# A change to a kernel

A Trainium2 kernel in raw Bass. Each change is traced through the code before it is run; then its result is given, and at the end why.

## The inputs

From the reference program:

~~~python
kernel_name = 'mk_decoder_preln_d1_seqx_r8_495d3c'
~~~

The reference program's inputs, by name, type and shape:

~~~text
x: float32 [4, 256, 256]
ctx_512: float32 [4, 256, 64]
L0_attn_Wqkv: float32 [768, 256]
L0_attn_Wout: float32 [256, 256]
L0_xattn_Wq: float32 [64, 64]
L0_xattn_Wk: float32 [64, 64]
L0_xattn_gamma_raw: float32 []
L0_ffn_gate_w: float32 [256, 64]
L0_ffn_bias: float32 [64]
L0_ffn_w_gate: float32 [64, 256, 96]
L0_ffn_w_up: float32 [64, 256, 96]
L0_ffn_w_down: float32 [64, 96, 256]
L0_ffn_ws_gate: float32 [256, 96]
L0_ffn_ws_up: float32 [256, 96]
L0_ffn_ws_down: float32 [96, 256]
~~~

## The kernel

This version passes the check below. Parts that the changes do not touch are left out, as marked.

~~~python
from contextlib import ExitStack
import numpy as np
import concourse.bass as bass
from concourse import mybir
F32 = mybir.dt.float32
BF16 = mybir.dt.bfloat16
I32 = mybir.dt.int32
ALU = mybir.AluOpType
ACT = mybir.ActivationFunctionType
AX = mybir.AxisListType.X
P = 128
B, S, E = 4, 256, 256
T = B * S
NT = T // P
TPB = S // P
H, D = 16, 16
# ... lines 17 to 19 left out
NE, KE, FF = 64, 6, 96
NG, KG = 8, 4
CAP = 2 * (2 * 128 * KE // NE)
CP = 64
SCALE = 2.5
NP = NE // 2
EPG = 8
PPG = EPG // 2
NSM = NE // EPG
GROUPS = ((0, 2), (2, 4), (4, 6), (6, 8))
NG2 = len(GROUPS)
RA = 8
RP = 22
ROW = 3 * E // 2
SLOTS = NE * CAP
FAR = 16384
NX = 4
# ... lines 37 to 43 stand in the diff
TERMS_K = (0, 1, 2, 0, 1, 0)
# ... lines 45 to 57 stand in the diff
AREAS = {"gen": [], "proj": [], "unit": [], "out": []}
USES = {"A1b": ("gen", "xnT"), "A1d": ("gen", "v"), "D1a": ("gen", "aT"), "D1d": ("gen", "onT"), "D1e": ("gen", "att"),
        "D3a": ("gen", "x3T"), "D3b": ("gen", "lg"), "X0": ("proj", "QT"), "X1": ("proj", "KT"), "A1c": ("proj", "qk"), "D1b": ("proj", "otok"),
        "P": ("gen", "pos")}
NORMS = []
for _st, _b in STEPS:
    if _st in USES:
        AREAS[USES[_st][0]].append((USES[_st][1], _b))
    NORMS += {"A1a": [("ln1", _b)], "D1e": [("ln2", _b)], "D2": [("ln3", _b)]}.get(_st, [])
    if _st == "X2":
        AREAS["unit"] += [("sim", 0), ("sim", 1)]
    if _st == "MT" and _b >= 1:
        AREAS["gen"] += [("mT", _b - 1)]
        AREAS["out"] += [(0, _b - 1), (1, _b - 1)]
# ... lines 72 to 80 stand in the diff
    return AREAS[area].index(name)
def decoder_kernel(nc, x, cosT, sinT, ctxT, wxT, wqkvT, woT, gamma, gate_w, bias, w_gu, w_dn, ws_gu, ws_dn, out):
    slot_dram = nc.dram_tensor("slot_rows", [SLOTS, ROW], F32, kind="Internal").ap()
    z_dram = nc.dram_tensor("expert_rows", [T * 8, E], F32, kind="Internal").ap()
    with ExitStack() as ctx:
# ... lines 86 to 89 left out
        def sem(name):
            return ctx.enter_context(nc.semaphore(name))
        res = sb("res", [P, NT, E])
        rows = sb("rows", [P, NT, ROW])
        x3 = rows[:, :, 0:E]
        meta = rows[:, :, E:ROW].rearrange("p t (e v) -> p t e v", v=2)
# ... lines 96 to 98 left out
        ring_dn = sb("ring_dn", [P, RA, 2, E])
        identf = sb("identf", [P, P])
        identb = sb("identb", [P, P], BF16)
        tri = sb("tri", [P, P], BF16)
        ones = sb("ones", [P, P], BF16)
# ... lines 104 to 114 left out
        gam = sb("gam", [P, 4])
# ... lines 116 to 121 left out
        ARENA = 31744
        arena = sb("arena", [P, ARENA])
        at = {"attention": 0, "moe": 0}
        def cut(phase, *shape, dt=F32):
            n = int(np.prod(shape))
            words = n if dt != BF16 else (n + 1) // 2
            a = arena[:, at[phase]:at[phase] + words]
            at[phase] += words
            if dt != F32:
                a = a.bitcast(dt)
            names = "abcde"[:len(shape)]
            if len(shape) > 1:
                a = a.rearrange(f"p ({' '.join(names)}) -> p {' '.join(names)}",
                                **{k: v for k, v in zip(names[1:], shape[1:])})
            return a
# ... lines 137 to 149 left out
        wo = cut(AT, 2, E)
# ... lines 151 to 162 left out
        otok = cut(AT, TPB, E)
        onT = cut(AT, 2, S)
        rec = cut(AT, TPB, H)
        mix = otok
        best = cut(AT, 2, 8)
        ctxs = prob[:, 0, :]
        wx = prob[:, 1, 0:2 * P].rearrange("p (a b) -> p a b", a=2)
# ... lines 170 to 176 stand in the diff
        hi2, lo2, ta2, tb2 = (cut(MO, NT * NG, 2) for _ in range(4))
        hi3, lo3, ta3, tb3 = (cut(MO, NT * NG, 1) for _ in range(4))
        gsum = cut(MO, NT, 12)
        gtop = cut(MO, NT, 8)
# ... lines 181 to 183 left out
        cand = cut(MO, NT, NE + 2)
        etop = cut(MO, NT, 8)
        epick = cut(MO, NT, 8)
        eout = cut(MO, NT, NE + 2)
        selb = cut(MO, 2 * NT - 1, NE, dt=BF16)
        wsel = cut(MO, NT, NE)
        wsum = cut(MO, NT)
        kept = cut(MO, NT, NE)
        goal = cut(MO, NT, NE)
        rank = cut(MO, NT, NE)
# ... lines 194 to 196 left out
        xg = arena[:, 0:NX * PPG * ROW].rearrange("p (x q w) -> p x q w", x=NX, q=PPG)
# ... lines 198 to 211 left out
        zin = cut(MO, NZ, KE, E)
        fin = cut(MO, NZ, E)
        unit = pb("unit", [P, 2, 1024])
        proj = pb("proj", [P, 1024])
        gen = pb("gen", [P, 512])
        outp = pb("outp", [P, 512])
        genb = gen[:, :].bitcast(BF16)
        x_in = [sem(f"x_in{b}") for b in range(B)]
        ctx_in, gamma_in, rope_in, wqkv_in, wo_in, moe_in = (sem(n) for n in ("ctx_in", "gamma_in", "rope_in", "wqkv_in", "wo_in", "moe_in"))
        stack_in = [sem(f"stack_in{b}") for b in range(B)]
        blank_out = sem("blank_out")
        placed = [sem(f"placed{k}") for k in range(KE)]
        z_zeroed = sem("z_zeroed")
        ring_in = [sem(f"ring_in{i}") for i in range(RP)]
        slots_in = [sem(f"slots_in{i}") for i in range(NX)]
        scattered = [sem(f"scattered{i}") for i in range(NY)]
        z_in = [sem(f"z_in{i}") for i in range(NZ)]
        out_done = [sem(f"out_done{i}") for i in range(NZ)]
        dve_step, act_step, pool_step = sem("dve_step"), sem("act_step"), sem("pool_step")
        full = {a: sem(f"{a}_full") for a in AREAS}
        free = {"gen": sem("gen_free"), "proj": sem("proj_free"), "out": sem("out_free"),
# ... lines 233 to 252 stand in the diff
            n = nth(area, name)
            if area == "unit":
                eng.wait_ge(free["unit"][n % 2], n // 2 + 1)
            else:
                eng.wait_ge(free[area], n + 1)
        def unit_free(name):
            return free["unit"][nth("unit", name) % 2]
# ... lines 260 to 264 left out
                return ring[:, s].rearrange("p e c g f -> p e c (g f)")
            return ring2[:, s - RA, 0:8 * FF].rearrange("p (e c n) -> p e c n", e=2, c=2)
        def down_weights(p):
            s = p % RP
            return ring_dn[:, s] if s < RA else ring2[:, s - RA, 8 * FF:].rearrange("p (e n) -> p e n", e=2)
        def probs_at(key):
            return prob[:, T_UNITS.index(key), :]
        block = ctx.enter_context(nc.Block())
        @block.sync
        def _(sp):
            xv = x.rearrange("(t p) e -> p t e", p=P)
            sp.dma_start(ctxs[0:DC, :], ctxT).then_inc(ctx_in, 16)
            sp.dma_start(wx[0:DC, :, 0:DC], wxT.rearrange("a k n -> k a n")).then_inc(ctx_in, 16)
            sp.dma_start(res[:, 0:TPB, :], xv[:, 0:TPB, :]).then_inc(x_in[0], 16)
            sp.dma_start(wqkv, wqkvT.rearrange("(c p) n -> p c n", p=P)).then_inc(wqkv_in, 16)
            sp.dma_start(cosb, cosT).then_inc(rope_in, 16)
            sp.dma_start(sinb, sinT).then_inc(rope_in, 16)
            sp.dma_start(gam[:, 0:1], gamma.to_broadcast((P, 1))).then_inc(gamma_in, 16)
            for b in range(1, B):
                sp.dma_start(res[:, TPB * b:TPB * b + TPB, :], xv[:, TPB * b:TPB * b + TPB, :]).then_inc(x_in[b], 16)
            sp.dma_start(wo, woT.rearrange("(c p) n -> p c n", p=P)).then_inc(wo_in, 16)
            sp.dma_start(gatew[:, :, :], gate_w.rearrange("(c p) n -> p c n", p=P)).then_inc(moe_in, 16)
            sp.dma_start(wsgu[:, :, :], ws_gu.rearrange("(c p) n -> p c n", p=P)).then_inc(moe_in, 16)
            sp.dma_start(wsdn[:, :], ws_dn).then_inc(moe_in, 16)
            sp.dma_start(biasb[:, :], bias.to_broadcast((P, NE))).then_inc(moe_in, 16)
            def ring_fill(p):
                sp.dma_start(gate_up_weights(p).rearrange("p e c n -> p (e c n)"), w_gu[p]).then_inc(ring_in[p % RP], 16)
                sp.dma_start(down_weights(p)[0:FF].rearrange("p e n -> p (e n)"), w_dn[p]).then_inc(ring_in[p % RP], 16)
            def stack(b, j):
                sp.wait_ge((part0, part1, part2)[j], b + 1)
                for a, dst, terms in ((0, qst, TERMS_Q), (1, kst, TERMS_K)):
                    src = parts[b % 2][:, j, 2 * a:2 * a + 2, :].rearrange("p c s -> p (c s)")
                    for n, term in enumerate(terms):
                        if term == j:
                            to = dst[b % 3][n * D:(n + 1) * D].rearrange("p (g c) s -> p g (c s)", c=2)
                            sp.dma_start(to, src).then_inc(stack_in[b], 16)
            later = {("A2d", 1): range(0, 1), ("A2d", 2): range(1, RA - 6), ("D3a", 1): range(RA - 6, RA + 5), ("D3a", 3): range(RA + 5, RP)}
            for stage, b in STEPS:
                if stage == "A2d":
                    if b >= 3:
                        filled(sp, "unit", (T_UNITS[-1], b - 3))
                    for j in range(3):
                        stack(b, j)
                    if b == B - 1:
                        sp.wait_ge(zero_ready, 1)
                        sp.dma_start(slot_dram.rearrange("(a p) w -> p a w", p=P), blank[:, :].unsqueeze(1).broadcast_to((P, SLOTS // P, ROW))).then_inc(blank_out, 16)
                        zv = z_dram.rearrange("(t p k) n -> t p k n", p=P, k=8)
                        for t in range(NT):
                            sp.dma_start(zv[t, :, 0:KE, :], zero[:, :].unsqueeze(1).broadcast_to((P, KE, E))).then_inc(z_zeroed, 16)
                if (stage, b) == ("D3a", 1):
                    filled(sp, "unit", (T_UNITS[-1], 2))
                    sp.wait_ge(adj_row, B)
                if (stage, b) == ("D3a", B - 1):
                    filled(sp, "gen", ("att", B - 1))
                for p in later.get((stage, b), ()):
                    ring_fill(p)
            def slots(g):
# ... lines 322 to 330 stand in the diff
                slots(g)
            for p in range(NP):
                if p % PPG == PPG - 1 and p // PPG + NX < NSM:
                    slots(p // PPG + NX)
                if p + RP < NP:
                    sp.wait_ge(y_full, p + 1)
                    ring_fill(p + RP)
            for s in range(NY):
                sp.wait_ge(scattered[s], 16 * (NP // NY))
            zv = z_dram.rearrange("(t p k) n -> t p k n", p=P, k=8)
            ov = out.rearrange("(t p) e -> t p e", p=P)
            def rows_in(i):
                t, cols = PIECES[i]
                sp.dma_start(zin[:, i % NZ, :, cols], zv[t, :, 0:KE, cols]).then_inc(z_in[i % NZ], 16)
# ... lines 345 to 351 stand in the diff
            for s in range(NZ):
                sp.wait_ge(out_done[s], 16 * len(range(s, len(PIECES), NZ)))
        @block.tensor
        def _(pe):
            mm = nc.tensor.matmul
            def claim(area, name):
                n = nth(area, name)
                if area == "unit":
                    if n >= 2:
                        pe.wait_ge(free["unit"][n % 2], n // 2)
                elif n >= 1:
                    pe.wait_ge(free[area], n)
            def context_projection(m):
                claim("proj", ("QT", 0) if m == 0 else ("KT", 0))
# ... lines 366 to 368 left out
                for n in range(2):
                    last = mm(proj[:, n * 512:(n + 1) * 512], wx[:, m, :], ctxs[:, n * 512:(n + 1) * 512], start=True, stop=True)
                last.then_inc(full["proj"], 1)
# ... lines 372 to 387 left out
            def project_qk(b):
# ... lines 389 to 394 left out
                last.then_inc(full["proj"], 1)
# ... lines 396 to 401 left out
            def s_unit(b, key):
# ... lines 403 to 405 left out
                for j in range(1024 // n):
                    h = 1024 // n * u + j
                    area = unit_at((key, b))[:, j * n:(j + 1) * n]
# ... lines 409 to 411 left out
            def t_unit(b, key):
# ... lines 413 to 415 left out
                for j in range(1024 // w):
                    h = 1024 // w * u + j
                    area = unit_at((key, b))[:, j * w:(j + 1) * w]
# ... lines 419 to 447 left out
            def units(n):
                def step(b):
                    if n == 0 and b >= 1:
                        emptied(pe, "gen", ("mT", b - 1))
                    if n == 0 and b < B:
                        pe.wait_ge(stack_in[b], 16 * 2 * len(TERMS_Q))
                    if b >= 1:
                        t_unit(b - 1, T_UNITS[n])
                    if b < B:
                        s_unit(b, S_UNITS[n])
                    if b >= 1 and n >= 3:
                        pv(b - 1, n - 3)
                return step
# ... lines 461 to 470 left out
            def heads_by_token(b):
# ... lines 472 to 476 left out
                last.then_inc(full["proj"], 1)
# ... lines 478 to 499 left out
            def router(b):
# ... lines 501 to 508 left out
            def shared_in(n):
                claim("unit", ("sg", n))
                emptied(pe, "gen", ("x3T", 2 * n + 1))
                for g in range(2):
                    for c in range(2):
                        last = mm(unit_at(("sg", n))[0:FF, g * 512:(g + 1) * 512], wsgu[:, c, g * FF:(g + 1) * FF], x3T[:, c, n * 512:(n + 1) * 512], start=(c == 0), stop=(c == 1))
                last.then_inc(full["unit"], 1)
            def shared_out(n):
                area, to = (("unit", unit_at(("sd", 0))), ("proj", proj))[n]
                claim(area, ("sd", n))
                emptied(pe, "unit", ("sg", n))
                for j in range(4):
                    t = 4 * n + j
                    last = mm(to[:, j * E:(j + 1) * E], hsh[0:FF, t * P:(t + 1) * P], wsdn[:, :], start=True, stop=True)
                last.then_inc(full[area], 1)
            def positions(n):
                claim("gen", ("pos", n))
                pe.wait_ge(sel_ready, n + 1)
                pe.wait_ge(order_ready, 1)
                pe.wait_ge(pick_ready, 1)
                sf = selb.rearrange("p t e -> p (t e)")
                t0, t1 = GROUPS[n]
# ... lines 531 to 543 stand in the diff
                    last = nc.tensor.transpose(unit[:, 0, (p % 2) * 512 + c * P:(p % 2) * 512 + (c + 1) * P], xg[:, g % NX, q, c * P:(c + 1) * P], identf[:, :])
                last.then_inc(xt_full, 1)
            def gate_up(p):
                if p == 0:
                    pe.wait_ge(moe_pads, 1)
# ... lines 549 to 552 left out
                for c in range(2):
                    for e in range(2):
                        last = mm(unit[CP * e:CP * e + CP, 1, (p % 2) * 512:(p % 2) * 512 + 2 * FF], xgT[:, p % 2, c, CP * e:CP * (e + 1)],
                                  gate_up_weights(p)[:, e, c], start=(c == 0), stop=(c == 1), tile_position=(0, CP * e))
                last.then_inc(gu_full, 1)
            def hidden(p):
                pe.wait_ge(hid_ready, p + 1)
                if p >= 1:
                    pe.wait_ge(ht_free, p)
                nc.tensor.transpose(outp[0:FF, 0:P], hid[:, p % 2, :], identf[:, :]).then_inc(ht_full, 1)
            def down(p):
                pe.wait_ge(ht_free, p + 1)
                if p >= 2:
                    pe.wait_ge(y_free, p - 1)
                for e in range(2):
                    last = mm(proj[CP * e:CP * e + CP, (p % 2) * 512:(p % 2) * 512 + E], hidT[0:FF, p % 2, CP * e:CP * (e + 1)],
                              down_weights(p)[0:FF, e, :], start=True, stop=True, tile_position=(0, CP * e))
                last.then_inc(y_full, 1)
# ... lines 571 to 584 stand in the diff
            keep_clock(WARM)
            for p in range(NP + 3):
                if p < NP:
                    tokens_in(p)
                if 0 <= p - 1 < NP:
                    gate_up(p - 1)
                if 0 <= p - 3 < NP:
                    down(p - 3)
                if 0 <= p - 2 < NP:
# ... lines 594 to 599 stand in the diff
            act_fn = nc.scalar.activation
            def link(ins):
                steps[0] += 1
                ins.then_inc(act_step, 1)
                sc.wait_ge(act_step, steps[0])
            def copy_ctx(name, dst):
                filled(sc, "proj", (name, 0))
                nc.scalar.copy(dst, proj[:, :]).then_inc(free["proj"], 1)
            def similarity():
                sc.wait_ge(gamma_in, 16)
                act_fn(gam[:, 1:2], gam[:, 0:1], ACT.Sigmoid).then_inc(gamma_sig, 1)
                for u in range(2):
                    filled(sc, "unit", ("sim", u))
                    nc.scalar.copy(simS[:, 4 * u:4 * u + 4, :].rearrange("p t s -> p (t s)"), unit[:, u, :]).then_inc(sim_ready, 1)
                    act_fn(adj[:, 4 * u:4 * u + 4, :].rearrange("p t s -> p (t s)"), unit[:, u, :], ACT.Sigmoid,
                           scale=1.0 / (HC * (DC // HC) ** 0.5)).then_inc(free["unit"][u], 1)
            def spread(dst, src, kind, b):
                k = int(kind[2]) - 1
                sc.wait_ge(norm_ready, NORMS.index((kind, b)) + 1)
# ... lines 619 to 627 left out
            def mixing(b):
                if b == 0:
                    sc.wait_ge(gamma_ready, 1)
                sc.wait_ge(norm_ready, NORMS.index(("ln2", b)) + 1)
# ... lines 632 to 636 left out
            def norm_dims(b):
                filled(sc, "gen", ("xnT", b))
                nc.scalar.copy(xnT[:, b % 2].rearrange("p c s -> p (c s)"), gen[:, :]).then_inc(free["gen"], 1)
            def values(b):
                filled(sc, "gen", ("v", b))
                if b == 0:
                    sc.wait_ge(vaug_ready, 1)
                if b >= 3:
                    filled(sc, "out", (1, b - 3))
                nc.scalar.copy(vaug[:, b % 3, :, :, 0:D], gen[:, :].rearrange("p (t h d) -> p t h d", t=TPB, h=H)).then_inc(free["gen"], 1)
            def first_part(b):
                sc.wait_ge(roped, b + 1)
                if b >= 2:
                    sc.wait_ge(stack_in[b - 2], 16 * 2 * len(TERMS_Q))
                nc.scalar.copy(parts[b % 2][:, 0], qkc).then_inc(part0, 1)
            def second_part(b):
                sc.wait_ge(rest_ready, b + 1)
                nc.scalar.copy(parts[b % 2][:, 1], qkc).then_inc(part1, 1)
            def head_outputs(b, half):
                filled(sc, "out", (half, b))
                if b >= 1:
                    filled(sc, "proj", ("otok", b - 1))
                nc.scalar.copy(oT[:, 2 * half:2 * half + 2, :].rearrange("p g s -> p (g s)"), outp[:, :]).then_inc(free["out"], 1)
            def exponentials(n):
                def step(m):
                    if m == 0:
                        return
                    b = m - 1
                    key = T_UNITS[n]
                    filled(sc, "unit", (key, b))
                    if b == 0 and n == 0:
                        filled(sc, "unit", ("sim", 1))
                    if b >= 1 and n == 0:
                        filled(sc, "out", (1, b - 1))
                    act_fn(prob[:, n, :], unit_at((key, b)), ACT.Exp, scale=D ** -0.5).then_inc(unit_free((key, b)), 1)
                    if n == 5:
                        head_outputs(b, 0)
                return step
# ... lines 675 to 680 stand in the diff
            def x3_dims(b):
# ... lines 682 to 706 stand in the diff
                    q = p - 1
                    sc.wait_ge(gu_full, q + 1)
                    if q >= 2:
                        sc.wait_ge(hid_ready, q - 1)
                    act_fn(act[:, q % 2, :], unit[:, 1, (q % 2) * 512:(q % 2) * 512 + FF], ACT.Silu).then_inc(act_ready, 1)
                if 0 <= p - 3 < NP:
                    q = p - 3
                    sc.wait_ge(y_full, q + 1)
                    if q >= NY:
# ... lines 716 to 721 stand in the diff
            def link(ins):
                steps[0] += 1
                ins.then_inc(pool_step, 1)
                gp.wait_ge(pool_step, steps[0])
            pool = nc.gpsimd
            link(pool.memset(cexp[:, 0:1], -0.5))
            link(pool.memset(identf[:, :], 0.0))
            pool.affine_select(out=identf[:, :], in_=identf[:, :], compare_op=ALU.not_equal, fill=1.0,
                               base=0, pattern=[[-1, P]], channel_multiplier=1).then_inc(ident_ready, 1)
            gp.wait_ge(ident_ready, 1)
            def inverse_root(kind, b):
                n = NORMS.index((kind, b))
# ... lines 734 to 738 left out
                link(pool.tensor_scalar(srs[:, :], mv[:, k, :, 1], EPS, None, ALU.add))
                link(pool.tensor_tensor(rstd[:, k, :], srs[:, :], cexp[:, 0:1].broadcast_to((P, TPB)), ALU.pow))
# ... lines 741 to 745 left out
            def constants():
# ... lines 747 to 753 left out
                link(pool.memset(masksT, 0.0))
                link(pool.affine_select(out=masksT, in_=masksT, compare_op=ALU.is_ge, fill=NEG, base=0,
                                        pattern=[[1, P]], channel_multiplier=-1))
                link(pool.memset(nmp, 0.0))
                link(pool.memset(sel, 0.0))
                for j in range(3):
                    end = pool.affine_select(out=sel, in_=sel, compare_op=ALU.not_equal, fill=1.0, base=-16 * j,
                                             pattern=[[-1, H], [0, P]], channel_multiplier=1)
                    if j < 2:
                        link(end)
                end.then_inc(const_ready, 1)
            def gamma_constants():
                gp.wait_ge(gamma_sig, 1)
                link(pool.tensor_scalar(gam[:, 2:3], gam[:, 1:2], -1.0, 1.0, ALU.mult, ALU.add))
                pool.tensor_scalar(gam[:, 3:4], gam[:, 1:2], 0.5, None, ALU.mult).then_inc(gamma_ready, 1)
                gp.wait_ge(gamma_ready, 1)
                link(pool.memset(blank[:, :], 0.0))
                pool.memset(blank[:, E:ROW].rearrange("p (e v) -> p e v", v=2)[:, :, 1], float(FAR)).then_inc(zero_ready, 1)
            def moe_constants():
# ... lines 773 to 779 stand in the diff
                pool.memset(keep[:, :, 0:1], 0.0).then_inc(order_ready, 1)
                gp.wait_ge(order_ready, 1)
            def times_sin(b):
                if b == 0:
                    return
                gp.wait_ge(shuffled, b)
                pool.tensor_tensor(qks, qks, sinb.unsqueeze(1).broadcast_to((P, 4, S)), ALU.mult).then_inc(sin_done, 1)
            def rope_sum(b):
                if b >= 1:
                    gp.wait_ge(sin_done, b + 1)
                    emptied(gp, "proj", ("qk", b))
# ... lines 791 to 803 left out
            def routing_constants(_):
                filled(gp, "gen", ("v", B - 1))
                gp.wait_ge(stack_in[B - 1], 16 * 2 * len(TERMS_Q))
# ... lines 807 to 815 left out
            def place_rows(n):
                if n and len(placements) == NT * KE:
                    gp.wait_ge(blank_out, 16)
                for _ in range(min(n, len(placements))):
                    t, k = placements.pop(0)
                    gp.wait_ge(place_ready, [t0 <= t < t1 for t0, t1 in GROUPS].index(True) + 1)
                    pool.indirect_dma_start(out=slot_dram, out_offset=bass.IndirectOffsetOnAxis(ap=place[:, t, k:k + 1], axis=0),
                                            in_=rows[:, t, :], in_offset=None, bounds_check=last_slot,
                                            oob_is_err=False).then_inc(placed[k], 16)
# ... lines 825 to 832 left out
            gp.wait_ge(x3_ready, B)
# ... lines 834 to 847 left out
        def _(ve):
# ... lines 849 to 856 left out
            def link(ins):
                need(mark(ins))
            def adjacency():
                rounds = (TOPA - 1) // 8
                col = (TOPA - 1) % 8
                for t in range(0, NT, 2):
# ... lines 863 to 876 left out
                    for i in range(2):
                        need(last[i])
                        ins = v.scalar_tensor_tensor(adj[:, t + i, :], simS[:, t + i, :], best[:, i, col:col + 1], adj[:, t + i, :], ALU.is_ge, ALU.mult)
# ... lines 880 to 892 left out
            def stats(kind, b, src):
                k = int(kind[2]) - 1
                if NORMS.index((kind, b)):
                    ve.wait_ge(var_ready, NORMS.index((kind, b)))
                ends = [mark(v.bn_stats(st6[:, t, :], src[:, t, :])) for t in range(TPB)]
                if kind == "ln1" and b:
                    ve.wait_ge(xn_ready, b)
                if kind == "ln3" and b:
                    ve.wait_ge(x3_ready, b)
                for t in range(TPB):
                    need(ends[t])
# ... lines 904 to 909 stand in the diff
            def rows_of(b):
                return res[:, TPB * b:TPB * b + TPB, :]
            def adj_of(b):
                return adj[:, TPB * b:TPB * b + TPB, :]
# ... lines 914 to 916 left out
            def rope_products(b):
                filled(ve, "proj", ("qk", b))
# ... lines 919 to 921 left out
                pv = proj[:, :].rearrange("p (m s) -> p m s", m=4)
                ins = v.stream_shuffle(qks.rearrange("p m s -> p (m s)"), proj[:, :], [i ^ HPC for i in range(32)])
# ... lines 924 to 927 left out
                v.tensor_tensor(qkc, pv, cosb.unsqueeze(1).broadcast_to((P, 4, S)), ALU.mult).then_inc(free["proj"], 1)
                if b == 0:
                    need(done)
                    v.tensor_tensor(qks, qks, sinb.unsqueeze(1).broadcast_to((P, 4, S)), ALU.mult).then_inc(sin_done, 1)
# ... lines 932 to 945 left out
            def shifts_turned(b):
                if b >= 1:
# ... lines 948 to 950 left out
                    v.tensor_copy(nmT, genb[:, 0:S]).then_inc(free["gen"], 1)
            def maxima(i):
                def step(b):
                    if b == B:
                        return
                    key = S_UNITS[i]
                    _, t, u = key
                    n = P * (t + 1)
                    c = 1024 // n
                    filled(ve, "unit", (key, b))
                    v.tensor_reduce(nmax[:, t, c * u:c * u + c], unit_at((key, b)).rearrange("p (h k) -> p h k", k=n), axis=AX,
                                    op=ALU.max, negate=True).then_inc(unit_free((key, b)), 1)
                return step
# ... lines 964 to 974 left out
            def add_transposed(b):
                filled(ve, "gen", ("aT", b))
                v.tensor_tensor(adj_of(b), adj_of(b), gen[:, :].rearrange("p (t e) -> p t e", t=TPB), ALU.add).then_inc(free["gen"], 1)
            def head_average(b):
# ... lines 979 to 983 left out
                v.tensor_tensor(otok.rearrange("p t (h d) -> p t h d", d=D), ov[:, :, :, 0:D],
                                rec.unsqueeze(3).broadcast_to((P, TPB, H, D)), ALU.mult).then_inc(free["proj"], 1)
            def attention_residual(b):
                filled(ve, "gen", ("att", b))
                v.tensor_tensor(rows_of(b), rows_of(b), gen[:, :].rearrange("p (t e) -> p t e", t=TPB), ALU.add).then_inc(free["gen"], 1)
                emptied(ve, "gen", ("att", b))
                stats("ln2", b, rows_of(b))
            def mixing(b):
                ve.wait_ge(norm_ready, NORMS.index(("ln2", b)) + 1)
                ve.wait_ge(spread_ready, b + 1)
                for t in range(TPB):
                    r = res[:, TPB * b + t, :]
# ... lines 996 to 998 left out
            def routing(n):
                t0, t1 = GROUPS[n]
                nt = t1 - t0
                ts = slice(t0, t1)
                gs = slice(t0 * NG, t1 * NG)
                if n == 0:
# ... lines 1005 to 1011 stand in the diff
                need(done)
                hi = mark(v.tensor_tensor(hi1[:, gs], g8[:, :, 0:4], g8[:, :, 4:8], ALU.max))
                yield
                lo = mark(v.tensor_tensor(lo1[:, gs], g8[:, :, 0:4], g8[:, :, 4:8], ALU.min))
# ... lines 1016 to 1066 left out
                v.tensor_scalar(chosen, eout[:, ts, 0:NE], -NEG / 10, None, ALU.is_ge).then_inc(sel_ready, 1)
                yield
                fl = lambda a: a.rearrange("p t e -> p (t e)")
                ve.wait_ge(sel_ready, n + 1)
# ... lines 1071 to 1090 left out
                v.tensor_tensor_scan(fl(rank[:, ts]), fl(keep[:, 0:nt, :]), fl(kept[:, ts]), 0.0, ALU.mult, ALU.add).then_inc(free["gen"], 1)
# ... lines 1092 to 1096 left out
                emptied(ve, "gen", ("pos", n))
                v.tensor_tensor(meta[:, ts, :, 1], rank[:, ts], tok8[:, ts].unsqueeze(2).broadcast_to((P, nt, NE)), ALU.add)
                yield
                need(done)
                v.tensor_scalar(place[:, ts], top8[:, ts], -1.0, float(FAR), ALU.mult, ALU.add).then_inc(place_ready, 1)
                yield
            routers = [routing(n) for n in range(NG2)]
            router_at = [0]
            def route_next(n):
# ... lines 1106 to 1109 left out
            def shared_hidden(n):
                ve.wait_ge(sh_act, n + 1)
                cols = slice(n * 512, (n + 1) * 512)
                v.tensor_tensor(hsh[0:FF, cols], ssh[0:FF, cols], unit_at(("sg", n))[0:FF, 512:1024], ALU.mult).then_inc(unit_free(("sg", n)), 1)
            def shared_add(n):
                area, of = (("unit", unit_at(("sd", 0))), ("proj", proj[:, :]))[n]
                filled(ve, area, ("sd", n))
# ... lines 1117 to 1123 stand in the diff
                for e in range(2):
                    first = (g % NX) * PPG * ROW + E + 2 * (EPG * g + e)
                    some = arena[CP * e:CP * e + CAP, first:first + PPG * (ROW + 4)].rearrange("p (q w) -> p q w", q=PPG)
                    v.tensor_copy(wslot[CP * e:CP * e + CAP, cols], some[:, :, 0])
                    ins = v.tensor_copy(rowi[CP * e:CP * e + CAP, cols], some[:, :, 1])
                ins.then_inc(index_ready, 1)
# ... lines 1130 to 1136 stand in the diff
                if stage == "G":
                    route_some(b)
                if stage == "D1a":
                    while at_tile[0] < TPB * (b + 1):
                        fill(1)
                if stage in run:
# ... lines 1143 to 1148 stand in the diff
                if p < NP:
                    ve.wait_ge(xt_full, p + 1)
                    if p >= 2:
                        ve.wait_ge(gu_full, p - 1)
                    if p == 0:
                        ve.wait_ge(moe_pads, 1)
                    v.tensor_copy(xgT[:, p % 2].rearrange("p c (e s) -> p (c e) s", e=2)[:, :, 0:CAP],
                                  unit[:, 0, (p % 2) * 512:(p % 2) * 512 + E].rearrange("p (a s) -> p a s", a=4)[:, :, 0:CAP]).then_inc(xt_free, 1)
                if 0 <= p - 1 < NP:
# ... lines 1158 to 1162 left out
                if 0 <= p - 2 < NP:
                    q = p - 2
                    ve.wait_ge(ht_full, q + 1)
                    if q >= 2:
                        ve.wait_ge(y_full, q - 1)
                    v.tensor_copy(hidT[0:FF, q % 2, :], outp[0:FF, 0:P]).then_inc(ht_free, 1)
# ... lines 1169 to 1175 stand in the diff
                z = zin[:, i % NZ]
                half = mark(v.tensor_tensor(z[:, 0:3, cols], z[:, 0:3, cols], z[:, 3:6, cols], ALU.add))
                need(half)
                pair = mark(v.tensor_tensor(z[:, 0, cols], z[:, 0, cols], z[:, 1, cols], ALU.add))
                rest = mark(v.tensor_tensor(z[:, 2, cols], z[:, 2, cols], res[:, t, cols], ALU.add))
                need(rest)
                v.tensor_tensor(fin[:, i % NZ, cols], z[:, 0, cols], z[:, 2, cols], ALU.add).then_inc(fin_ready, 1)
# ... lines 1183 to 1224 left out
~~~

## The check

Each version is built for the chip and then run in the instruction-level simulator with its race detector on. The run must end, and the outputs must be finite and agree with the reference within bounds. A version can fail by a data race, a semaphore race, a deadlock, NaN or inf, wrong values, a read of memory that it has not written, or a refusal by the build. The simulator fills memory that was never written with NaN and refuses most reads of bytes that still belong to an earlier tile.

## Change 1, to the kernel above

~~~diff
--- before.py
+++ after.py
@@ -37,7 +37,9 @@
 NY = 8
 NZ = 8
 PIECES = [(t, slice(0, E)) for t in range(NT - 1)] + [(NT - 1, slice(0, E // 2)), (NT - 1, slice(E // 2, E))]
-WARM = 14
+BY_PE = (1, 4, 6)
+BY_DVE = tuple(i for i in range(len(PIECES)) if i not in BY_PE)
+WARM_IN, WARM, WARM_OUT = 10, 30, 18
 EPS = 1e-5
 NEG = -1e30
 TERMS_Q = (0, 0, 0, 1, 1, 2)
@@ -45,13 +47,7 @@
 KT = len(TERMS_Q) * D
 HPC = P // D
 STEPS = [(step[:-1] if step[0] not in "FGZ" else step[0], int(step[-1] if step[0] not in "FGZ" else step[1:])) for step in """
-    A1a0 X00 A1a1 A1b0 A1c0 A2a0 X10 A1d0 A2b0 A2c0 A1b1 A1c1 A2d0 X20 A2a1 MT0 A2b1 F27 U00 U10 A2c1 A2d1 A1a2 A1d1 U20
-    A1b2 F13 U30 U40 A1c2 A1d2 A2a2 U50 A2b2 F2 MS0 A1a3 ME0 MT1 F12 A2c2 U01 F8 A1b3 A2d2 U11 A1c3 A2a3 U21 F11 U31 F3
-    A2b3 U41 F2 A2c3 F1 U51 MS1 ME1 F1 MT2 A2d3 F9 U02 F7 A1d3 U12 D1b0 D1a0 D1c0 F5 U22 F1 D1d0 D1e0 F1 U32 U42 F1 D20
-    U52 ME2 MS2 MT3 F8 D3a0 F5 U03 F3 D1a1 F1 U13 D1b1 F1 D3b0 R0 V0 D1c1 U23 D1d1 G21 F7 G1 D1e1 U33 F4 D1a2 U43 G19
-    D21 U53 MS3 P0 MT4 F10 G99 D3a1 ME3 Z6 U04 Z2 D1b2 D3b1 F9 R1 F29 Z4 D1c2 F5 G2 F1 U14 F12 D1d2 G15 U24 F16 G3 D1e2
-    G17 U34 G2 F1 G99 F8 U44 P1 D22 U54 D1a3 ME4 F8 D1b3 F4 D3a2 F18 D1c3 F51 Sa0 G2 F10 Z2 D1d3 D3b2 F6 R2 G7 Z7 F8
-    D1e3 G18 Z4 F22 G8 F6 P2 G6 F1 MS4 D23 Z19 D3a3 F7 G99 F1 Z6 F16 D3b3 F11 R3 Sb0 F7 Z4 Sc0 F27 Z8 F99 Z1
+    A1a0 X00 A1a1 A1b0 A1c0 A2a0 X10 A1d0 A2b0 A2c0 A1b1 A1c1 A2d0 X20 A2a1 MT0 A2b1 F27 U00 U10 A2c1 A2d1 A1a2 A1d1 U20 A1b2 F13 U30 U40 A1c2 A1d2 A2a2 U50 A2b2 F2 MS0 A1a3 ME0 MT1 F12 A2c2 U01 F8 A1b3 A2d2 U11 A1c3 A2a3 U21 F11 U31 F3 A2b3 U41 F2 A2c3 F1 U51 MS1 ME1 F1 MT2 A2d3 F9 U02 F7 A1d3 U12 D1b0 D1a0 D1c0 F5 U22 F1 D1d0 D1e0 F1 U32 U42 F1 D20 U52 ME2 MS2 MT3 F8 D3a0 F5 U03 F3 D1a1 F1 U13 D1b1 F1 D3b0 R0 V0 D1c1 U23 D1d1 G21 F7 G1 D1e1 U33 F4 D1a2 U43 G19 D21 U53 MS3 P0 MT4 F10 G99 D3a1 ME3 Z6 U04 Z2 D1b2 D3b1 F9 R1 F29 Z4 D1c2 F5 G2 F1 U14 F12 D1d2 G15 U24 F16 G3 D1e2 G17 U34 G2 F1 G99 F8 U44 P1 D22 U54 D1a3 ME4 F8 D1b3 F4 D3a2 F18 D1c3 F51 G2 F10 Z2 D1d3 D3b2 F6 R2 G7 Z7 F8 D1e3 G18 Z4 F22 G8 F6 P2 G6 F1 MS4 D23 Z19 D3a3 F7 G99 F1 Z6 F16 D3b3 F11 R3 F7 Z4 F27 Z8 F99 Z1
 """.split()]
 S_UNITS = [("S", 0, 0), ("S", 0, 1), ("S", 1, 0), ("S", 1, 1), ("S", 1, 2), ("S", 1, 3)]
 T_UNITS = [("T", 1, 0), ("T", 0, 0), ("T", 0, 1), ("T", 1, 1), ("T", 0, 2), ("T", 0, 3)]
@@ -72,9 +68,7 @@
     if _st[0] == "U":
         _n = int(_st[1])
         AREAS["unit"] += [(T_UNITS[_n], _b - 1)] * (_b >= 1) + [(S_UNITS[_n], _b)] * (_b < B)
-    if _st in ("Sa", "Sc"):
-        AREAS["unit"] += [("sg" if _st == "Sa" else "sd", _b)]
-AREAS["unit"] += [(_n, _i) for _n, _i in (("sg", 0), ("sd", 0), ("sg", 1)) if (_n, _i) not in AREAS["unit"]]
+AREAS["unit"] += [("sg", 0), ("sg", 1), ("sd", 0)]
 AREAS["gen"] += [("pos", NG2 - 1)]
 AREAS["proj"] += [("sd", 1)]
 def nth(area, name):
@@ -170,7 +164,6 @@
         cq = prob[:, 2, :]
         ck = prob[:, 3, :]
         MO = "moe"
-        logit = cut(MO, NT, NE)
         score = cut(MO, NT, NE)
         sbias = cut(MO, NT, NE)
         hi1, lo1 = cut(MO, NT * NG, 4), cut(MO, NT * NG, 4)
@@ -233,20 +226,20 @@
                 "unit": [sem("unit_free0"), sem("unit_free1")]}
         ident_ready, pads_ready, const_ready, order_ready, pick_ready, moe_pads = (
             sem(n) for n in ("ident_ready", "pads_ready", "const_ready", "order_ready", "pick_ready", "moe_pads"))
-        zero_ready = sem("zero_ready")
+        zero_ready, ones_ready = sem("zero_ready"), sem("ones_ready")
         gamma_sig, gamma_ready, vaug_ready = sem("gamma_sig"), sem("gamma_ready"), sem("vaug_ready")
         var_ready, norm_ready, spread_ready = sem("var_ready"), sem("norm_ready"), sem("spread_ready")
         xn_ready, shuffled, sin_done, roped, part0, rest_ready, part1, part2 = (
             sem(n) for n in ("xn_ready", "shuffled", "sin_done", "roped", "part0", "rest_ready", "part1", "part2"))
         shift_ready, sim_ready, adj_row = (sem(n) for n in ("shift_ready", "sim_ready", "adj_row"))
         x3_ready = sem("x3_ready")
-        score_ready, sel_ready, place_ready = sem("score_ready"), sem("sel_ready"), sem("place_ready")
+        sel_ready, place_ready = sem("sel_ready"), sem("place_ready")
         sh_act = sem("sh_act")
         index_ready = sem("index_ready")
         xt_full, xt_free, gu_full, act_ready, hid_ready, ht_full, ht_free, y_full, y_free = (
             sem(n) for n in ("xt_full", "xt_free", "gu_full", "act_ready", "hid_ready", "ht_full", "ht_free",
                              "y_full", "y_free"))
-        fin_ready = sem("fin_ready")
+        fin_ready, sum_full, sum_free = sem("fin_ready"), sem("sum_full"), sem("sum_free")
         def filled(eng, area, name):
             eng.wait_ge(full[area], nth(area, name) + 1)
         def emptied(eng, area, name):
@@ -322,9 +315,9 @@
                 if g >= NX:
                     sp.wait_ge(xt_full, PPG * (g - NX + 1))
                     sp.wait_ge(index_ready, g - NX + 1)
-                for e in range(2):
-                    src = slot_dram[(2 * g + e) * PPG * CAP:(2 * g + e + 1) * PPG * CAP].rearrange("(s q) w -> s (q w)", q=PPG)
-                    sp.dma_start(xg[CP * e:CP * e + CAP, g % NX].rearrange("p q w -> p (q w)"), src).then_inc(slots_in[g % NX], 16)
+                src = slot_dram[2 * g * PPG * CAP:2 * (g + 1) * PPG * CAP].rearrange("(e s q) w -> e s (q w)", e=2, q=PPG)
+                to = arena[:, (g % NX) * PPG * ROW:(g % NX + 1) * PPG * ROW].rearrange("(e s) w -> e s w", e=2)[:, 0:CAP]
+                sp.dma_start(to, src).then_inc(slots_in[g % NX], 16)
             for k in range(KE):
                 sp.wait_ge(placed[k], 16 * NT)
             for g in range(NX):
@@ -345,7 +338,10 @@
             for i in range(NZ):
                 rows_in(i)
             for i, (t, cols) in enumerate(PIECES):
-                sp.wait_ge(fin_ready, i + 1)
+                if i in BY_PE:
+                    sp.wait_ge(sum_free, BY_PE.index(i) + 1)
+                else:
+                    sp.wait_ge(fin_ready, BY_DVE.index(i) + 1)
                 sp.dma_start(ov[t, :, cols], fin[:, i % NZ, cols]).then_inc(out_done[i % NZ], 16)
                 if i + NZ < len(PIECES):
                     rows_in(i + NZ)
@@ -531,13 +527,13 @@
                 for j in range(t1):
                     last = mm(gen[:, t0 * NE:t1 * NE], ones[:, :] if j else tri[:, :], sf[:, (NT - 1 - j + t0) * NE:(NT - 1 - j + t1) * NE], start=(j == 0), stop=(j == t1 - 1))
                 last.then_inc(full["gen"], 1)
-            def keep_clock(n):
+            def keep_clock(n, area=proj):
                 for _ in range(n):
-                    mm(proj[:, 0:384], ones[:, :], ones[:, :].unsqueeze(1).broadcast_to((P, 3, P)), start=True, stop=True)
+                    mm(area[:, 0:384], ones[:, :], ones[:, :].unsqueeze(1).broadcast_to((P, 3, P)), start=True, stop=True)
             def tokens_in(p):
                 g, q = divmod(p, PPG)
                 if q == 0:
-                    pe.wait_ge(slots_in[g % NX], 32 * (g // NX + 1))
+                    pe.wait_ge(slots_in[g % NX], 16 * (g // NX + 1))
                 if p >= 2:
                     pe.wait_ge(xt_free, p - 1)
                 for c in range(2):
@@ -571,14 +567,16 @@
             run = {"X0": lambda b: context_projection(0), "X1": lambda b: context_projection(1), "X2": lambda b: similarity(),
                    "A1b": transpose_norm, "A1c": project_qk, "A1d": project_v, "MT": shifts_turned, "ME": last_outputs,
                    "D1a": adjacency_turned, "D1b": heads_by_token, "D1d": heads_by_dim, "D1e": project_out,
-                   "D3a": transpose_x3, "D3b": router, "Sa": shared_in, "Sc": shared_out, "P": positions, **{f"U{n}": units(n) for n in range(6)}}
+                   "D3a": transpose_x3, "D3b": router, "P": positions, **{f"U{n}": units(n) for n in range(6)}}
+            pe.wait_ge(ones_ready, 1)
+            keep_clock(WARM_IN)
             for stage, b in STEPS:
                 if stage in run:
                     run[stage](b)
             positions(NG2 - 1)
-            if ("Sc", 0) not in STEPS:
-                shared_out(0)
+            shared_in(0)
             shared_in(1)
+            shared_out(0)
             emptied(pe, "unit", ("sd", 0))
             emptied(pe, "unit", ("sg", 1))
             pe.wait_ge(placed[KE - 3], 16 * NT)
@@ -594,6 +592,19 @@
                     hidden(p - 2)
             pe.wait_ge(y_free, NP)
             shared_out(1)
+            pe.wait_ge(ht_free, NP)
+            keep_clock(WARM_OUT, outp)
+            emptied(pe, "gen", ("pos", NG2 - 1))
+            emptied(pe, "proj", ("sd", 1))
+            for n, i in enumerate(BY_PE):
+                t, cols = PIECES[i]
+                pe.wait_ge(z_in[i % NZ], 16 * (i // NZ + 1))
+                if n >= 2:
+                    pe.wait_ge(sum_free, n - 1)
+                area = gen[:, (n % 2) * E:(n % 2) * E + E]
+                for k in range(KE):
+                    mm(area, identf[:, :], zin[:, i % NZ, k, cols], start=(k == 0), stop=False)
+                mm(area, identf[:, :], res[:, t, cols], start=False, stop=True).then_inc(sum_full, 1)
         @block.scalar
         def _(sc):
             steps = [0]
@@ -675,6 +686,8 @@
             def last_outputs(m):
                 if m >= 1:
                     head_outputs(m - 1, 1)
+                if m == B:
+                    act_fn(gam[:, 0:1], gam[:, 1:2], ACT.Sigmoid)
             def output_dims(b):
                 filled(sc, "gen", ("onT", b))
                 nc.scalar.copy(onT.rearrange("p c s -> p (c s)"), gen[:, :]).then_inc(free["gen"], 1)
@@ -682,25 +695,21 @@
                 moe_input(b)
                 filled(sc, "gen", ("x3T", b))
                 nc.scalar.copy(x3T[:, :, b * S:(b + 1) * S], gen[:, :].rearrange("p (c s) -> p c s", c=2)).then_inc(free["gen"], 1)
-            def logits(b):
+            def scores(b):
+                if b == 0:
+                    filled(sc, "gen", ("v", B - 1))
                 filled(sc, "gen", ("lg", b))
-                nc.scalar.copy(logit[:, TPB * b:TPB * b + TPB, :], gen[:, 0:TPB * NE].rearrange("p (t e) -> p t e", t=TPB)).then_inc(free["gen"], 1)
-            def scores(n):
-                t0, t1 = GROUPS[n]
-                tiles = slice(t0, t1)
-                if n == 0:
-                    filled(sc, "gen", ("v", B - 1))
-                emptied(sc, "gen", ("lg", t1 // TPB - 1))
-                act_fn(score[:, tiles, :], logit[:, tiles, :], ACT.Sigmoid).then_inc(score_ready, 1)
+                act_fn(score[:, TPB * b:TPB * b + TPB, :], gen[:, 0:TPB * NE].rearrange("p (t e) -> p t e", t=TPB), ACT.Sigmoid).then_inc(free["gen"], 1)
             def shared_silu(n):
                 filled(sc, "unit", ("sg", n))
                 act_fn(ssh[0:FF, n * 512:(n + 1) * 512], unit_at(("sg", n))[0:FF, 0:512], ACT.Silu).then_inc(sh_act, 1)
             run = {"X0": lambda b: copy_ctx("QT", cq), "X1": lambda b: copy_ctx("KT", ck), "X2": lambda b: similarity(),
                    "A1a": norm1, "D2": mixing, "A1b": norm_dims, "A1d": values, "A2b": first_part, "A2d": second_part, "ME": last_outputs,
-                   "D1d": output_dims, "D3a": x3_dims, "D3b": logits, "R": scores, "Sa": shared_silu, **{f"U{n}": exponentials(n) for n in range(6)}}
+                   "D1d": output_dims, "D3a": x3_dims, "D3b": scores, **{f"U{n}": exponentials(n) for n in range(6)}}
             for stage, b in STEPS:
                 if stage in run:
                     run[stage](b)
+            shared_silu(0)
             shared_silu(1)
             for p in range(NP + 3):
                 if 0 <= p - 1 < NP:
@@ -716,6 +725,9 @@
                         sc.wait_ge(scattered[q % NY], 16 * (q // NY))
                     sc.wait_ge(index_ready, q // PPG + 1)
                     act_fn(yrow[:, q % NY, :], proj[:, (q % 2) * 512:(q % 2) * 512 + E], ACT.Copy, scale=wslot[:, q:q + 1]).then_inc(y_free, 1)
+            for n, i in enumerate(BY_PE):
+                sc.wait_ge(sum_full, n + 1)
+                nc.scalar.copy(fin[:, i % NZ, :], gen[:, (n % 2) * E:(n % 2) * E + E]).then_inc(sum_free, 1)
         @block.gpsimd
         def _(gp):
             steps = [0]
@@ -773,7 +785,6 @@
                 link(pool.memset(tri[:, :], 1.0))
                 link(pool.affine_select(out=tri[:, :], in_=tri[:, :], compare_op=ALU.is_ge, fill=0.0, base=-1,
                                         pattern=[[1, P]], channel_multiplier=-1))
-                link(pool.memset(ones[:, :], 1.0))
                 link(pool.iota(ebase[:, :].rearrange("p (g q e) -> p g q e", q=PPG, e=2), pattern=[[-EPG * CAP, NSM], [-1, PPG], [-PPG * CAP, 2]], base=FAR, channel_multiplier=0, allow_small_or_imprecise_dtypes=True))
                 link(pool.iota(tok8[:, :], pattern=[[8 * P, NT]], base=-1, channel_multiplier=8, allow_small_or_imprecise_dtypes=True))
                 link(pool.memset(keep[:, :, :], 1.0))
@@ -904,6 +915,7 @@
                     ins = v.bn_aggr(mv[:, k, t, :], st6[:, t, :])
                 ins.then_inc(var_ready, 1)
             def pads():
+                v.memset(ones[:, :], 1.0).then_inc(ones_ready, 1)
                 v.memset(ctxs[DC:P, :], 0.0)
                 v.memset(wx[DC:P, :, :], 0.0)
                 v.memset(wx[0:DC, :, DC:P], 0.0).then_inc(pads_ready, 1)
@@ -1005,7 +1017,7 @@
                     ve.wait_ge(stack_in[B - 1], 16 * 2 * len(TERMS_Q))
                     filled(ve, "gen", ("v", B - 1))
                     ve.wait_ge(pick_ready, 1)
-                ve.wait_ge(score_ready, n + 1)
+                emptied(ve, "gen", ("lg", (t1 - 1) // TPB))
                 done = mark(v.tensor_tensor(sbias[:, ts], score[:, ts], biasb[:, :].unsqueeze(1).broadcast_to((P, nt, NE)), ALU.add))
                 yield
                 g8 = sbias[:, ts].rearrange("p t (g j) -> p (t g) j", j=NE // NG)
@@ -1117,7 +1129,7 @@
                 r = res[:, 4 * n:4 * n + 4, :].rearrange("p t e -> p (t e)")
                 v.tensor_tensor(r, r, of, ALU.add).then_inc(free["proj"] if n else unit_free(("sd", 0)), 1)
             def slot_meta(g):
-                ve.wait_ge(slots_in[g % NX], 32 * (g // NX + 1))
+                ve.wait_ge(slots_in[g % NX], 16 * (g // NX + 1))
                 if g == 0:
                     ve.wait_ge(moe_pads, 1)
                 cols = slice(PPG * g, PPG * (g + 1))
@@ -1130,7 +1142,7 @@
             pads()
             run = {"A1a": norm1_stats, "A2a": rope_products, "A2b": rope_sum, "A2c": first_rest, "A2d": third_part,
                    "MT": shifts_turned, "MS": shift_parts, "D1a": add_transposed, "D1c": head_average, "D1e": attention_residual,
-                   "D2": mixing, "R": route_next, "Sb": shared_hidden, "Sd": shared_add, **{f"U{n}": maxima(n) for n in range(6)}}
+                   "D2": mixing, "R": route_next, **{f"U{n}": maxima(n) for n in range(6)}}
             for stage, b in STEPS:
                 if stage == "F":
                     fill(b)
@@ -1143,6 +1155,7 @@
                     run[stage](b)
             for _ in routers[NG2 - 1]:
                 pass
+            shared_hidden(0)
             shared_hidden(1)
             shared_add(0)
             for p in range(NP + 3):
@@ -1169,7 +1182,8 @@
                 if p % PPG == 1 and p // PPG < NSM:
                     slot_meta(p // PPG)
             shared_add(1)
-            for i, (t, cols) in enumerate(PIECES):
+            for i in BY_DVE:
+                t, cols = PIECES[i]
                 ve.wait_ge(z_in[i % NZ], 16 * (i // NZ + 1))
                 if i >= NZ:
                     ve.wait_ge(out_done[i % NZ], 16 * (i // NZ))
~~~

### Trace

1. The hunks, in the diff's order.
 - `WARM` goes from 14 to 30. `WARM_IN`, `WARM_OUT`, `BY_PE` and `BY_DVE` are new.
 - STEPS loses Sa0, Sb0 and Sc0. The unit list ends sg0, sg1, sd0.
 - `logit` is dropped, so the later router cuts of MO move down 512 words.
 - Semaphores: `ones_ready`, `sum_full` and `sum_free` arrive, and `score_ready` goes.
 - The slot load becomes one DMA with a split partition axis. Its waits go from 32 to 16.
 - The output loop on sync waits `sum_free` for pieces 1, 4 and 6.
 - PE: early `keep_clock(WARM_IN)` on proj, late `keep_clock` on outp, and three piece sums into `gen`.
 - ACT: a dummy Sigmoid in `last_outputs`, `scores` straight from PSUM, and copies of the sums to `fin`.
 - Pool loses the `ones` memset and DVE gains it.
 - DVE: the router waits on `emptied lg`, `shared_hidden(0)` moves, and the tail runs over `BY_DVE`.

2. Unit list. PE issues `shared_in(0)`, `shared_in(1)`, `shared_out(0)`, matching sg0, sg1, sd0. sd0 takes the half of sg0, and `emptied(pe, "unit", ("sg", n))` waits for it. ACT runs silu 0 then 1. DVE runs hidden 0, hidden 1, then `shared_add(0)`. Could this cycle? Hidden 0 needs only `sh_act` 1, and silu 0 needs only sg0 filled. The remaining router finishes on DVE from `pos` 3, which PE issued before `shared_in(0)`. No cycle forms. sg uses two banks, and hidden reads bank 1 only after `sh_act`, so ACT and DVE stay apart.

3. `ones`. DVE writes it in `pads()` with `.then_inc(ones_ready, 1)`, and PE waits for that before its first `keep_clock`. All later uses are on PE after that wait. Ten dummy matmuls write proj[:, 0:384], one bank of 384 fp32. X0 then writes proj from the same queue, where matmuls complete in program order. The Pool chain only loses one link, and `link` counts its own steps, so no value shifts.

4. Scores. `score` now sits at arena word 0, where `logit` was. Is an attention operand there still being read? The old logits at word 0 waited only on lg; the new write waits for v of batch 3 as well, for b == 0. Pieces moved down land where other router buffers lay, whose router waits (stack_in, v 3) remain. Lines 137 to 149 are left out, so the exact tenants cannot be named. On readiness, `emptied(ve, "gen", ("lg", (t1 - 1) // TPB))` gives batches 0, 1, 2 and 3 for groups ending at 2, 4, 6 and 8. The Sigmoid carries that increment.

5. Dummy Sigmoid. It reads gam[:, 1:2], which ACT wrote with `gamma_sig`. Is the same-engine read ordered? Pool waits `gamma_sig` before raising `gamma_ready`, and ACT waits that in `mixing(0)`, long before ME4. Column 0 has no later printed reader.

6. Slot load. CAP = 2·(1536 // 64) = 48, and ROW = 384. Source rows (e s q) cover 2·48·4 = 384 rows in the old order. The target has dims e (step 64 partitions, count 2), s (step 1 partition, count 48) and w (1536 words). The Trainium skill's DMA page warns that an SBUF-side pattern whose non-leading dim steps whole partitions builds and runs but mis-addresses, since the partition comes from dim 0 only. Here s is dim 1, and 48 of 64 cannot merge. On the chip this is a serious suspicion. Whether the simulator reads the pattern flat or by that rule is not shown, so it stays a possible fault. The semaphore count is consistent: one DMA gives 16, first trip waits 16 and group 7 waits 16·2 on slot 3. Reuse of a slot keeps its `xt_full` and `index_ready` waits.

7. Tail indices. There are 9 pieces. `BY_DVE` = (0, 2, 3, 5, 7, 8), so fin_ready runs 1 to 6, and `sum_free` 1 to 3. Pieces 1, 4 and 6 are full width and below NZ = 8, so `fin` needs no reuse wait there. Piece 8 reloads zin[0] after piece 0's `fin_ready`. PE waits z_in[1], [4], [6] at 16. `res` is final because PE waits for sd0 and sd1 emptied. The matmul operands are identf, zin and res, all F32 in SBUF.

8. Does the order stall? PE waits `y_free` NP, then `shared_out(1)`, then `ht_free` NP and sd1. DVE reaches `shared_add(1)` without needing `sum_free`. ACT reaches its copies after all y. `keep_clock(WARM_OUT, outp)` follows the last `hidT` copy through `ht_free`. No wait here is unmeetable.

9. The sums in `gen`. `gen = pb("gen", [P, 512])` is 2 KiB, one bank. Area n = 0 is columns 0:256, n = 1 is 256:512, n = 2 is 0:256. For accumulation, group 1's `start` clears bits of the whole bank, but group 0 has already issued all seven matmuls and its data stay. Values hold.

10. Concurrency in that bank. At n = 0, the last matmul raises `sum_full` to 1. ACT then runs `nc.scalar.copy(fin[:, i % NZ, :], gen[:, (n % 2) * E:(n % 2) * E + E])`, reading columns 0:256. PE at n = 1 waits only for z_in[4] (piece 4 was requested with the first eight), because `if n >= 2:` skips the sum_free wait. It writes columns 256:512 on all 128 partitions while ACT may be reading. At n = 2, PE waits `sum_free` 1, so copy 0 is done, but copy 1 of columns 256:512 may run while PE writes 0:256.

11. Does the disjoint column range excuse this? The Trainium skill's PSUM page says that a TensorE write and a ScalarE read in one bank and quadrant collide even at disjoint columns, and advises guarding by bank. The printed ping-pongs on `unit` and `proj` step 512 columns, so their halves sit in different banks; this one steps 256. No semaphore closes the overlap, and with piece 4 already loaded it is the expected schedule.

12. Ranking. The unordered PE write and ACT read in the gen bank is met in the tail. The slot load's split partitions come earlier but depend on how the pattern is interpreted. Byte ranges in step 10 are properly ordered, so a checker that looks only at bytes would let it through. The forecast is a PSUM bank conflict, with real room for a pass.

Verdict before the run: it fails with a data race (chance of passing: 42 in 100).

### Result

The version was refused by the build.

~~~text
AssertionError: Cannot rearrange SBTensorHandle or PSumTensorHandle across different partitions
  line 1236, in kernel: decoder_kernel(nc, *args)
  line 266, in decoder_kernel: @block.sync
  line 324, in _: slots(g)
  line 319, in slots: to = arena[:, (g % NX) * PPG * ROW:(g % NX + 1) * PPG * ROW].rearrange("(e s) w -> e s w", e=2)[:, 0:CAP]
~~~

## Trying a fix

Step 6 suspected this split of the partition axis; the build refuses it outright at line 319, the `to` rearrange of `arena`. A repair can give each partition half its own DMA; `slots_in` then gains 32 per load and both 16-step waits must follow.

~~~diff
--- before.py
+++ after.py
@@ -316,7 +316,7 @@
                     sp.wait_ge(xt_full, PPG * (g - NX + 1))
                     sp.wait_ge(index_ready, g - NX + 1)
-                src = slot_dram[2 * g * PPG * CAP:2 * (g + 1) * PPG * CAP].rearrange("(e s q) w -> e s (q w)", e=2, q=PPG)
-                to = arena[:, (g % NX) * PPG * ROW:(g % NX + 1) * PPG * ROW].rearrange("(e s) w -> e s w", e=2)[:, 0:CAP]
-                sp.dma_start(to, src).then_inc(slots_in[g % NX], 16)
+                for e in range(2):
+                    src = slot_dram[(2 * g + e) * PPG * CAP:(2 * g + e + 1) * PPG * CAP].rearrange("(s q) w -> s (q w)", q=PPG)
+                    sp.dma_start(xg[CP * e:CP * e + CAP, g % NX].rearrange("p q w -> p (q w)"), src).then_inc(slots_in[g % NX], 16)
             for k in range(KE):
                 sp.wait_ge(placed[k], 16 * NT)
@@ -534,5 +534,5 @@
                 g, q = divmod(p, PPG)
                 if q == 0:
-                    pe.wait_ge(slots_in[g % NX], 16 * (g // NX + 1))
+                    pe.wait_ge(slots_in[g % NX], 32 * (g // NX + 1))
                 if p >= 2:
                     pe.wait_ge(xt_free, p - 1)
@@ -1130,5 +1130,5 @@
                 v.tensor_tensor(r, r, of, ALU.add).then_inc(free["proj"] if n else unit_free(("sd", 0)), 1)
             def slot_meta(g):
-                ve.wait_ge(slots_in[g % NX], 16 * (g // NX + 1))
+                ve.wait_ge(slots_in[g % NX], 32 * (g // NX + 1))
                 if g == 0:
                     ve.wait_ge(moe_pads, 1)
~~~

Each DMA now names 48 consecutive partitions, so no partition axis is split, and both consumers wait for the full 32 per load. The count is that of the passing version. The refusal hid everything after it: the shifted arena buffers and the `gen` bank shared by the PE sums and ACT copies, which steps 10 and 11 flag, are still untested. The bank overlap is the main risk; a pass is somewhat likelier than not. Chance of passing: 60 in 100.

The patched version failed with a data race.

~~~text
PsumBankConflict: PSUM bank conflict (core 0): PE WRITE(gen) and the earlier Activation READ(gen) both use PSUM bank 6, partitions 0-31, and nothing orders them: the earlier instruction is Activation instruction #159 and engine PE is only synchronized with Activation instructions through #158. Two engines may not access one 2048-byte PSUM bank within the same 32-partition quadrant at the same time, reads included and whether or not their bytes overlap (here partitions 0-127 on Activation and 0-127 on PE): the bank is one single-ported RAM per partition and the hardware does not arbitrate. On trn2 the NEFF runs to completion and NRT reports TRAINIUM_NC_ERROR_TYPE_PSUM_COLLISION (NRT_EXEC_COMPLETED_WITH_ERR, code 1004), a colliding read can return corrupted data and a colliding Activation or DVE write is mostly dropped; measured for every pairing of a PE write, an Activation read or write and a DVE read or write in one block, clean across quadrants and across banks. Order the two with a semaphore wait, or put them on different banks. (neuron-cc's scheduler fences such pairs, in a pass 
~~~

### A second try, on top of the first

The first fault is gone: the kernel builds with the paired slot loads, and the fault that steps 10 and 11 found now shows. The message (cut at its end) gives a PE write and Activation read #159 of `gen`, bank 6, with PE synchronized only through #158. By the code, `y_free` at NP covers ACT's last scaled copy, so #159 is likely the first copy into `fin`. For n = 1, `if n >= 2:` skips the wait, and columns 256:512 lie in the same 512-word bank. The change's `area = gen[:, (n % 2) * E:(n % 2) * E + E]` set this off. The two buffers need separate banks. `proj` has two, at a step of 512, already emptied by `y_free` and `sd` 1; one more wait would serialize sums with copies.

~~~diff
--- before.py
+++ after.py
@@ -602,5 +602,5 @@
                 if n >= 2:
                     pe.wait_ge(sum_free, n - 1)
-                area = gen[:, (n % 2) * E:(n % 2) * E + E]
+                area = proj[:, (n % 2) * 512:(n % 2) * 512 + E]
                 for k in range(KE):
                     mm(area, identf[:, :], zin[:, i % NZ, k, cols], start=(k == 0), stop=False)
@@ -728,5 +728,5 @@
             for n, i in enumerate(BY_PE):
                 sc.wait_ge(sum_full, n + 1)
-                nc.scalar.copy(fin[:, i % NZ, :], gen[:, (n % 2) * E:(n % 2) * E + E]).then_inc(sum_free, 1)
+                nc.scalar.copy(fin[:, i % NZ, :], proj[:, (n % 2) * 512:(n % 2) * 512 + E]).then_inc(sum_free, 1)
         @block.gpsimd
         def _(gp):
~~~

Sums 0 and 2 use the first bank of `proj`, sum 1 the second. Sum 2 waits for `sum_free` 1, so copy 0 has ended, and copy 1 reads the other bank. Earlier readers of `proj` are covered by `y_free` at NP and the wait for `sd` 1 emptied. No counts or space change. A later fault in the output tail or in the values could still be hidden, but the printed waits look complete. Chance of passing: 85 in 100.

The patched version passed the check.

The pass confirms the paired slot loads together with the sums in the two banks of `proj`; the patched version was not run on a chip. The patch cures both faults and keeps sums and copies free to overlap. It gives up the single slot DMA. That #159 is the first copy is a guess that rests on left-out ACT lines. The wait for `gen` emptied of `pos` is left over, since the sums no longer use that bank.

## Why change 1 failed

The deciding rule comes from the build: in raw Bass, an `SBTensorHandle` or `PSumTensorHandle` may not be rearranged across partitions, whatever slice follows. The Trainium skill's DMA page takes the partition from dim 0 only, and says such an access builds but mis-addresses; here the build refused first. One DMA per e with p kept whole protected the load before.

The second rule stands in the message of the first patched version: two engines may not access one PSUM bank within the same 32-partition quadrant at the same time. The sums in `gen` came with the change.

On a chip. The build refuses this version, so no program exists and nothing reaches a chip.

The trace in hindsight. Step 6 reached the line and went wrong in its outcome. It recalled the warning and then asked only whether the simulator reads the pattern flat, assuming without a check that the build accepts it. The build comes first. The printed code gave a hint: the other printed SBUF and PSUM rearranges, such as `"p (c s) -> p c s"`, keep p whole, and `slots` had used one DMA per e.

Step 12 then ranked this below the bank conflict, although a refusal is met on every schedule.

Steps 10 and 11 describe a second fault, which the first try's run confirmed once the refusal was gone. Step 11's "the expected schedule" is still stronger than the lines show: the run proves that nothing orders the two accesses, not when they happen. Steps 10 and 11 hold on the missing order.

To carry over. When a change rearranges an SBUF or PSUM tensor, for instance to merge per-half DMAs into one, check whether the rearrange crosses the partition axis, and ask whether the build accepts it before asking what the DMA would do. Then check the faults that a refusal would hide, such as two halves of one PSUM bank used by two engines in the same quadrant with nothing to order them.
